# A change to a kernel

A Trainium2 kernel in raw Bass. Each change is traced through the code before it is run; then its result is given, and at the end why.

## The inputs

From the reference program:

~~~python
kernel_name = 'mk_prb_d1_jaxref_r4_a31bfd'
_drawn_inputs = setup_inputs
def setup_inputs(seed: int=0):
    np.random.seed(seed)
    _w = jnp.asarray
    def _L0_attn_setup():
        import jax, jax.numpy as jnp
        import numpy as np
        import math
        B, L, D_MODEL = (2, 512, 256)
        NUM_HEADS = 16
        FEATURE_DIM = 16
        HEAD_DIM = D_MODEL // NUM_HEADS
        EPS = 1e-12
        def taylor_exp(x):
            d = x.shape[-1]
            r2 = math.sqrt(2.0)
            rd = math.sqrt(d)
            rrd = math.sqrt(rd)
            x2 = (x[..., :, None] * x[..., None, :]).reshape(*x.shape[:-1], d * d) / r2
            ones = jnp.ones_like(x[..., :1])
            return jnp.concatenate([ones, x / rrd, x2 / rd], axis=-1)
        key = jax.random.key(seed)
        k0, k1, k2, k3, k4 = jax.random.split(key, 5)
        hidden_states = jax.random.normal(k0, (B, L, D_MODEL), dtype=jnp.float32)
        s = 1.0 / math.sqrt(D_MODEL)
        Wq = jax.random.normal(k1, (FEATURE_DIM * NUM_HEADS, D_MODEL), dtype=jnp.float32) * s
        Wk = jax.random.normal(k2, (FEATURE_DIM * NUM_HEADS, D_MODEL), dtype=jnp.float32) * s
        Wv = jax.random.normal(k3, (NUM_HEADS * HEAD_DIM, D_MODEL), dtype=jnp.float32) * s
        Wo = jax.random.normal(k4, (D_MODEL, NUM_HEADS * HEAD_DIM), dtype=jnp.float32) * s
        return {'hidden_states': hidden_states, 'Wq': Wq, 'Wk': Wk, 'Wv': Wv, 'Wo': Wo}
    _L0_attn_in = _L0_attn_setup()
    def _L0_ffn_setup():
        import jax, jax.numpy as jnp
        import numpy as np
        E = 8
        TOP_K = 2
        DIM = 256
        HID = 512
        key = jax.random.key(seed)
        k1, k2, k3, k4, k5 = jax.random.split(key, 5)
        s = 0.02
        x = jax.random.normal(k1, (2, 512, DIM), dtype=jnp.float32)
        Wg = jax.random.normal(k2, (DIM, E), dtype=jnp.float32) * s
        W1 = jax.random.normal(k3, (E, DIM, HID), dtype=jnp.float32) * s
        W2 = jax.random.normal(k4, (E, DIM, HID), dtype=jnp.float32) * s
        W3 = jax.random.normal(k5, (E, HID, DIM), dtype=jnp.float32) * s
        return {'x': x, 'Wg': Wg, 'W1': W1, 'W2': W2, 'W3': W3}
    _L0_ffn_in = _L0_ffn_setup()
    _d = {'L0_attn_hidden_states': _L0_attn_in['hidden_states'], 'L0_attn_Wq': _L0_attn_in['Wq'], 'L0_attn_Wk': _L0_attn_in['Wk'], 'L0_attn_Wv': _L0_attn_in['Wv'], 'L0_attn_Wo': _L0_attn_in['Wo'], 'L0_ffn_Wg': _L0_ffn_in['Wg'], 'L0_ffn_W1': _L0_ffn_in['W1'], 'L0_ffn_W2': _L0_ffn_in['W2'], 'L0_ffn_W3': _L0_ffn_in['W3']}
    _x0 = _d['L0_attn_hidden_states']
    _d['L0_attn_hidden_states'] = jax.random.normal(jax.random.fold_in(jax.random.key(seed), 1), (8, 512, 256), dtype=_x0.dtype)
    del _x0
    return _d
def setup_inputs(seed=0):
    import zlib
    import numpy as np
    out = dict(_drawn_inputs(seed))
    spreads = {}
    factors = {'L0_ffn_Wg': 3.884, 'L0_ffn_W1': 3.387, 'L0_ffn_W2': 3.356, 'L0_ffn_W3': 3.354}
    for name, (base, spread) in spreads.items():
        noise = np.random.default_rng([zlib.crc32(name.encode()), seed]).standard_normal(out[name].shape)
        drawn = base * np.exp(spread * noise) if base else spread * noise
        out[name] = jnp.asarray(drawn.astype(out[name].dtype))
    for name, factor in factors.items():
        out[name] = (out[name] * factor).astype(out[name].dtype)
    return out
~~~

## The kernel

This version passes the check below. Parts that the changes do not touch are left out, as marked.

~~~python
from contextlib import ExitStack
import concourse.bass as bass
from concourse import mybir
P = 128
NTOK = 4096
D = 256
NB = NTOK // P
NBATCH = 8
NE = 8
HID = 512
H = 16
NT = 2 * NB + NE - 1
NEG = -3.0e38
HA = 17
GR = 4
XW = D + NE + 8
VW = D + NE
PAIRS = 2 * NTOK // NBATCH
SPARE = 2 * NTOK
LAST = NBATCH - 1
NQ = 4 * NBATCH
UNITS = 9
WARM = 36
MOVES = 64
W12_WITH = {(1, 1): 0, (1, 2): 1, (2, 1): 2, (2, 2): 3, (3, 1): 4, (3, 2): 5, (4, 1): 6, (4, 2): 7, (7, 0): 8}
W12_LOW_WITH = {(1, 2): 0, (1, 3): 1, (2, 2): 2, (2, 3): 3, (3, 2): 4, (3, 3): 5, (4, 2): 6, (4, 3): 7, (7, 2): 8}
F32 = mybir.dt.float32
BF16 = mybir.dt.bfloat16
F32R = mybir.dt.float32r
I32 = mybir.dt.int32
U32 = mybir.dt.uint32
ALU = mybir.AluOpType
ACT = mybir.ActivationFunctionType
AX = mybir.AxisListType
PARTS = ((0, 0), (0, 1), (1, 0))
def slot_a(n):
    return [("C", 0, 0)] if n == 0 else []
def slot_b(n):
    b, qd = divmod(n, 4)
    if qd == 0:
        steps = [("T", b, 0), ("c", b, 2)]
    elif b == LAST:
        steps = [("o", b - 1, qd - 1)] if qd < 3 else []
    elif qd == 1:
        steps = [("x", b + 1, 0), ("x", b + 1, 1)]
    elif qd == 2:
        steps = [("c", b + 1, 0)]
    else:
        steps = [("o", b - 1, 0)] if b else []
    return steps + ([("t", (n - 1) // 4, (n - 1) % 4)] if n else []) + ([("G", 0, 0)] if n == NQ - 1 else [])
def slot_c(n):
    b, qd = divmod(n, 4)
    if qd == 0:
        return [("c", b, 3)] + ([("y", b - 1, 1)] if b else []) + [("r", b, 0)]
    if b == LAST:
        return [("y", b, 0)] if qd == 3 else []
    if qd == 3:
        return ([("o", b - 1, 1)] if b else []) + [("y", b, 0), ("C", b + 1, 0)]
    return ([("c", b + 1, 1)] if qd == 1 else []) + [("v", b + 1, 2 * qd - 2), ("v", b + 1, 2 * qd - 1)]
def sends_after(n, m):
    b, qd = divmod(n, 4)
    if m == 2:
        return None
    i = 3 * qd + min(m, 2) - (3 if b == LAST else 4)
    if b == LAST and i >= 5:
        return {5: (b, 5, 7), 6: (b, 7, 8)}.get(i)
    return (b, i, i + 1) if 0 <= i < 8 else None
FIRST = (("x", 0, 0), ("x", 0, 1), ("c", 0, 1), ("c", 0, 0), *(("v", 0, i) for i in range(4)))
END = (("t", LAST, 3), ("y", LAST, 1), ("o", LAST, 0), ("o", LAST, 1))
def made(b, k):
    return 4 * b + (2 - k if k < 2 else k + 1)
def misc_uses():
    table, used = {}, [0, 0, 0]
    steps = list(FIRST)
    for n in range(NQ):
        steps += slot_a(n) + slot_b(n) + slot_c(n)
    for i, key in enumerate(steps + list(END)):
        used[i % 3] += 1
        table[key] = (i % 3, used[i % 3])
    return table, used
def build(nc, x, wqk, wv, wo, w12, w3, out):
    with ExitStack() as ctx:
        s = {}
        def signals(*names):
            for n in names:
                s[n] = ctx.enter_context(nc.semaphore(n))
        org = -(-nc.sbuf_base // 64) * 64
        room = (nc.sbuf_usable_end - org) // 32 * 8
        class Region:
            def __init__(self, lo, hi):
                self.at, self.hi = lo, hi
            def take(self, name, words, dt=F32, shape=None):
                lo, self.at = self.at, self.at + -(-words // 8) * 8
                assert self.at <= self.hi, (name, self.at, self.hi)
                n = words * 2 if dt == BF16 else words
                t = nc.alloc_sbuf_tensor_at(name, [P, n], dt, offset=org + 4 * lo)[:, :]
                if shape is None:
                    return t
                dims = "abcdef"[:len(shape)]
                return t.rearrange(f"p ({' '.join(dims)}) -> p {' '.join(dims)}", **dict(zip(dims, shape)))
        keep = Region(0, 344)
        ident = keep.take("ident", P)
        glist = keep.take("glist", 72, I32)
        texp = keep.take("texp", 72, I32)
        pidx = keep.take("pidx", 2, I32)
        pf = keep.take("pf", 2)
        warm = keep.take("warm", 1)
        ids_i = keep.take("ids_i", 32, I32)
        minus = keep.take("minus", 4)
        A0 = room - 49152
        B0, D0, E0 = A0 + 8192, A0 + 16384, A0 + 32768
        W3h = Region(A0, B0).take("w3h", 8192, F32R, (NE * 4, D))
        W3l = Region(B0, D0).take("w3l", 8192, F32R, (NE * 4, D))
        W3r = Region(B0, D0).take("w3r", 8192, F32, (NE * 4, D))
        W12h = Region(D0, E0).take("w12h", 16384, F32R, (NE * 4, HID))
        W12l = Region(E0, room).take("w12l", 16384, F32R, (NE * 4, HID))
        W12r = Region(E0, room).take("w12r", 16384, F32, (NE * 4, HID))
        banks = ctx.enter_context(nc.psum_tensor("banks", [P, 8, 512], F32))
        rm = Region(344, A0)
        xg = rm.take("xg", GR * XW, F32, (GR, XW))
        xgh = rm.take("xgh", 256, F32R, (2, P))
# ... lines 122 to 131 left out
        CT = rq.take("CT", 16, F32, (4, 4))
# ... lines 133 to 137 left out
        cum = rq.take("cum", 72, F32, (NE + 1, NE))
        gap = rq.take("gap", 64, F32, (NBATCH, NE))
        cb = rq.take("cb", NE)
        off = rq.take("off", NE)
        sel = rq.take("sel", 64, F32, (NBATCH, NE))
        cumt = rq.take("cumt", NE)
        gapt = rq.take("gapt", NE)
        rown = rq.take("rown", P)
        lists = rq.take("lists", P)
        def w3_hi(n, e):
            return Region(A0 + 1024 * n, A0 + 1024 * e)
        def w3_lo(n, e):
            return Region(B0 + 1024 * n, B0 + 1024 * e)
        def w12_hi(n):
            return Region(D0 + 1024 * n, D0 + 1024 * n + 1024)
        def w12_lo(n):
            return Region(E0 + 1024 * n, E0 + 1024 * n + 1024)
        rg = [w3_hi(2 * g, 2 * g + 2) for g in range(2)]
        Q2 = [rg[g].take(f"Q2{g}", 2048, F32R, (2, 2, 512)) for g in range(2)]
# ... lines 157 to 168 left out
        gt8 = rr.take("gt8", 64, F32, (NE, NE))
        step8 = rr.take("step8", 64, F32, (NBATCH, NE))
        iota = rr.take("iota", P)
        i128 = rr.take("i128", 32)
        ge8 = rr.take("ge8", 64, F32, (NE, NE))
        L = rr.take("L", 32, F32, (4, NE))
# ... lines 175 to 214 left out
        xs_d = nc.dram_tensor("xs_scr", (SPARE + P, XW), F32, kind="Internal").ap()
# ... lines 216 to 226 left out
        MISC, USED = misc_uses()
        def done(e, *key):
            m, n = MISC[key]
            e.wait_ge(s[f"m{m}"], n)
        def release(i, *key):
            i.then_inc(s[f"m{MISC[key][0]}"], 1)
        def bank(*key):
            return banks[:, 5 + MISC[key][0], :]
        def bb(ap, n=NB):
            return ap.unsqueeze(2).to_broadcast([P, n, NE])
        def be(ap, n=NB):
            return ap.unsqueeze(1).to_broadcast([P, n, NE])
        def unit(n):
            return slice(2 * n, 2 * n + 2)
        def rows(n):
            return slice(4 * n, 4 * n + 4)
        def x_landed(e, b):
            e.wait_ge(s[f"d_x{b % 4}"], 16 * (b // 4 + (b % 4 != 0)))
        def out_sent(e, b):
            e.wait_ge(s[f"d_o{b % 4}"], 32 * (b // 4 + 1))
        def move_q(e, b, g, h):
            done(e, "c", b, 2 * g)
            for r in range(4):
                to, of = 32 * r + 16 * (1 - h), 32 * r + 16 * h
                e.dma_start(Q2[g][to:to + 16, h].bitcast(F32), Q2[g][of:of + 16, h].bitcast(F32)).then_inc(s[f"d_q{g}{h}"], 16)
        def move_k(e, b, g, h):
            done(e, "c", b, 2 * g + 1)
            for r in range(4):
                to, of = 32 * r + 16 * (1 - h), 32 * r + 16 * h
                e.dma_start(K2[to:to + 16, g, h, :].bitcast(F32), Kt[of:of + 16, :].bitcast(F32)).then_inc(s[f"d_k{g}{h}"], 16)
        def sync_program(e):
            for i in (0, 2):
                e.dma_start(xa[0][:, i, :], xin[0][:, i, :]).then_inc(s[f"d_xc{i}"], 16)
            e.dma_start(wqk_r[:], wqk).then_inc(s["d_wqk"], 16)
            e.wait_ge(s["d_wqk"], 16)
            e.dma_start(wo_r[:], wo).then_inc(s["d_wo"], 16)
            e.dma_start(xa[1][:], xin[1]).then_inc(s["d_x1"], 16)
            e.wait_ge(s["d_x1"], 16)
            def store_out(b, h):
                done(e, "o", b, h)
                e.dma_start(ores[b][:, 2 * h:2 * h + 2, :], xa[b % 4][:, 2 * h:2 * h + 2, :]).then_inc(s[f"d_o{b % 4}"], 16)
            def load_w12(n):
                e.dma_start(W12r[:, unit(n), :], w12[:, unit(n), :]).then_inc(s[f"d_w{n}"], 16)
            def load_w3(n):
                e.dma_start(W3r[:, rows(n), :], w3[:, rows(n), :]).then_inc(s[f"d_t{n}"], 16)
            move_q(e, 0, 0, 0)
            move_k(e, 0, 0, 1)
            move_q(e, 0, 0, 1)
            for b in (2, 3):
                e.dma_start(xa[b][:], xin[b]).then_inc(s[f"d_x{b}"], 16)
            e.wait_ge(s["c_z"], 2)
            e.dma_start(xs_d[SPARE:SPARE + P, :], zero[:]).then_inc(s["d_z"], 16)
            e.dma_start(out[NTOK:NTOK + P, :], zero[:, 0:D]).then_inc(s["d_z"], 16)
            for b in range(NBATCH):
                for h in range(2):
                    move_q(e, b, 1, h)
                for h in range(2):
                    move_k(e, b, 1, h)
                if b == 0:
                    e.wait_ge(s["v_wa"], 3)
                if b < 4:
                    load_w12(2 * b)
                if b == LAST:
                    e.wait_ge(s["p_qk"], 4 * NBATCH)
                    load_w12(11)
                if b < LAST:
                    for h in range(2):
                        move_k(e, b + 1, 0, h)
                    for h in range(2):
                        move_q(e, b + 1, 0, h)
                if b:
                    store_out(b - 1, 0)
                if b == LAST - 1:
                    e.wait_ge(s["p_v"], 4 * NBATCH)
                    load_w12(9)
                if b == LAST:
                    load_w12(12)
                if b:
                    store_out(b - 1, 1)
                if b < 4:
                    load_w12(2 * b + 1)
                if b:
                    out_sent(e, b - 1)
                    if b + 3 < NBATCH:
                        e.dma_start(xa[(b + 3) % 4][:], xin[b + 3]).then_inc(s[f"d_x{(b + 3) % 4}"], 16)
                if b == 5:
                    load_w12(8)
                elif b == 6:
                    load_w12(10)
            e.wait_ge(s["d_g1"], 16)
            e.wait_ge(s["p_av"], NQ)
            for n in range(4):
                load_w3(n)
            load_w12(13)
            e.wait_ge(s["p_t"], NQ)
            for n in range(4, 6):
                load_w3(n)
            store_out(LAST, 0)
            store_out(LAST, 1)
            done(e, "G", 0, 0)
            e.wait_ge(s["v_te"], 1)
            for n in range(6, 8):
                load_w3(n)
            e.wait_ge(s["p_o"], 2 * NBATCH)
            load_w12(14)
            out_sent(e, LAST)
            load_w12(15)
            e.wait_ge(s["d_sc"], 16 * NT)
        def gpsimd_program(e):
            def root(b):
                u = b % 2
                e.wait_ge(s["v_ve"], b + 1)
                e.tensor_tensor(sm[:, u, 1, :], sm[:, u, 0, :], minus[:], ALU.pow).then_inc(s["g_rt"], 1)
            e.memset(ones[:], 1.0).then_inc(s["c_ones"], 1)
            e.wait_ge(s["c_ones"], 1)
            e.affine_select(out=ident[:], in_=ones[:], pattern=[[-1, P]], compare_op=ALU.is_equal, fill=0.0,
                            base=0, channel_multiplier=1).then_inc(s["c_id"], 1)
            e.iota(pidx[:, 0:1], pattern=[[0, 1]], base=0, channel_multiplier=1).then_inc(s["c_p"], 1)
            e.iota(iota_i[:], pattern=[[1, P]], base=0, channel_multiplier=0).then_inc(s["c_iota"], 1)
            e.iota(ids_i[:], pattern=[[P, NB]], base=0, channel_multiplier=1).then_inc(s["c_ids"], 1)
# ... lines 347 to 362 left out
            e.wait_ge(s["c_const"], 2)
            e.tensor_scalar(i8m[:], i8, -8.0, None, ALU.add).then_inc(s["c_const"], 1)
            e.affine_select(out=gt8[:], in_=ones[:, 0:64].rearrange("p (i j) -> p i j", j=NE), pattern=[[1, NE], [-1, NE]],
                            compare_op=ALU.is_gt, fill=0.0, base=0, channel_multiplier=0).then_inc(s["c_const"], 1)
            e.affine_select(out=ge8[:], in_=ones[:, 0:64].rearrange("p (i j) -> p i j", j=NE), pattern=[[1, NE], [-1, NE]],
                            compare_op=ALU.is_ge, fill=0.0, base=0, channel_multiplier=0).then_inc(s["c_const"], 1)
            e.tensor_scalar(i128[:], iota[:, 0:32], 128.0, None, ALU.mult).then_inc(s["c_const"], 1)
            e.tensor_scalar(dummy[:], iota[:], float(SPARE), None, ALU.add).then_inc(s["c_const"], 1)
            for u in range(2):
                e.memset(xb[u][:, :, D + NE:XW], 0.0).then_inc(s["c_const"], 1)
# ... lines 373 to 375 left out
            def number(b):
                e.wait_ge(s["c_ids"], 1)
                e.wait_ge(s["c_const"], 9)
                if b >= 2:
                    e.wait_ge(s[f"d_xs{b % 2}"], 128 * (b // 2))
                e.tensor_copy(xb[b % 2][:, :, D + NE].bitcast(I32), ids_i[:, 4 * b:4 * b + 4]).then_inc(s["g_id"], 1)
                e.wait_ge(s["g_id"], b + 1)
            def send(b, i0, i1):
# ... lines 384 to 388 left out
                for i in range(i0, i1):
                    k, blk = divmod(i, 4)
                    e.indirect_dma_start(xs_d, bass.IndirectOffsetOnAxis(slots[:, k, 4 * b + blk:4 * b + blk + 1].bitcast(U32), 0),
                                         xb[b % 2][:, blk, :], None).then_inc(s[f"d_xs{b % 2}"], 16)
            def mask(n):
                b, qd = divmod(n, 4)
                for m, (v, sq) in enumerate(((T0[n % 2][:, :, 0:P], 2), (T1[:, :, 0:P], 4), (T2[:, :, 0:P], 6), (T2[:, :, P:2 * P], 6))):
                    if m == 2 and qd == 2 and b < NBATCH - 2:
                        root(b + 2)
                    e.wait_ge(s["a_s"], 6 * n + sq)
# ... lines 399 to 402 left out
            def gather(t):
                if t >= GR:
                    e.wait_ge(s["v_xw"], t - GR + 1)
                    e.wait_ge(s["p_gt"], t - GR + 1)
                e.indirect_dma_start(xg[:, t % GR, :], None, xs_d,
                                     bass.IndirectOffsetOnAxis(glist[:, t:t + 1].bitcast(U32), 0)).then_inc(s[f"d_g{t % GR}"], 16)
            def scatter(t):
                e.wait_ge(s["v_yo"], t + 1)
                if t == 0:
                    for b in range(4, NBATCH):
                        out_sent(e, b)
                    e.wait_ge(s["d_z"], 32)
                else:
                    e.wait_ge(s["d_sc"], 16 * t)
                e.indirect_dma_start(out, bass.IndirectOffsetOnAxis(xw[:, t % 4, NE:NE + 1].bitcast(U32), 0), yo[:, t % 2, :], None,
                                     compute_op=ALU.add).then_inc(s["d_sc"], 16)
            root(1)
            for n in range(NQ):
                mask(n)
            done(e, "G", 0, 0)
            e.wait_ge(s["p_s"], 6 * NQ)
            e.wait_ge(s["d_xs0"], 512)
            e.wait_ge(s["d_xs1"], 512)
# ... lines 426 to 432 left out
        def scalar_program(e):
# ... lines 434 to 436 left out
            def squares0(n):
                for h in range(2):
                    e.wait_ge(s["p_s"], 6 * n + h + 1)
                    if n >= 2 and h == 0:
                        e.wait_ge(s["p_av"], n - 1)
                    e.activation(T0[n % 2][:, 2 * h:2 * h + 2, :], banks[:, 2 * h:2 * h + 2, :], ACT.Square, scale=0.25,
                                 bias=1.0).then_inc(s["a_s"], 1)
            def squares1(n):
                for h in range(2):
                    e.wait_ge(s["p_s"], 6 * n + h + 3)
                    if n and h == 0:
                        e.wait_ge(s["p_av"], n)
                    e.activation(T1[:, 2 * h:2 * h + 2, :], banks[:, 2 * h:2 * h + 2, 0:384], ACT.Square, scale=0.25,
                                 bias=1.0).then_inc(s["a_s"], 1)
            def squares2(n):
                for h in range(2):
                    e.wait_ge(s["p_s"], 6 * n + h + 5)
                    e.activation(T2[:, 2 * h:2 * h + 2, :], banks[:, 2 * h:2 * h + 2, P:512], ACT.Square, scale=0.25,
                                 bias=1.0).then_inc(s["a_s"], 1)
            def step(kind, b, k):
                if kind == "x":
                    e.wait_ge(s["p_x"], 2 * b + k + 1)
                    if b:
                        e.wait_ge(s["p_qk"], 4 * b)
                    e.activation(xTh[:, k, :], bank("x", b, k), ACT.Copy).then_inc(s["a_xh"], 1)
                elif kind == "c":
                    e.wait_ge(s["p_qk"], made(b, k))
                    g = k // 2
                    both = bank("c", b, k).unsqueeze(1).to_broadcast([P, 2, 512])
                    if k % 2 == 0:
                        e.activation(Q2[g][:, :, 0, :], both, ACT.Copy).then_inc(s["a_qh"], 1)
                    else:
                        e.activation(K2[:, g], both, ACT.Copy).then_inc(s["a_kh"], 1)
                elif kind == "C":
                    e.wait_ge(s["p_c"], b + 1)
                    if b:
                        e.wait_ge(s["p_ct"], b)
                    else:
                        e.wait_ge(s["c_cs0"], 1)
                    release(e.activation(Cs[:, :, 0:HA], bank("C", b, 0)[:, 0:4 * HA].rearrange("p (r c) -> p r c", r=4),
                                         ACT.Copy), "C", b, 0)
                elif kind == "y":
                    e.wait_ge(s["p_y"], 2 * b + k + 1)
                    if b:
                        e.wait_ge(s["p_o"], 2 * b)
                    e.activation(yTh[:, k, :], bank("y", b, k), ACT.Copy).then_inc(s["a_yt"], 1)
            def exponent(b):
                e.wait_ge(s["v_d"], b + 1)
                e.activation(gx[:, 0, :], gx[:, 0, :], ACT.Exp).then_inc(s["a_ex"], 1)
            def w12_high(n):
                e.wait_ge(s[f"d_w{n}"], 16)
                e.activation(W12h[:, unit(n), :], W12r[:, unit(n), :], ACT.Copy).then_inc(s["a_wh"], 1)
            def w3_high(n):
                e.wait_ge(s[f"d_t{n}"], 16)
                e.activation(W3h[:, rows(n), :], W3r[:, rows(n), :], ACT.Copy).then_inc(s["a_th"], 1)
            e.wait_ge(s["d_wqk"], 16)
            e.activation(Wqh[:], wqk_r[:], ACT.Copy).then_inc(s["a_wa"], 1)
            for item in FIRST[0:2]:
                step(*item)
            e.wait_ge(s["d_wv"], 16)
            e.activation(Wvh[:], wv_r[:], ACT.Copy).then_inc(s["a_wa"], 1)
            for item in FIRST[2:]:
                step(*item)
            move_k(e, 0, 0, 0)
            e.wait_ge(s["d_wo"], 16)
            e.activation(Woh[:], wo_r[:], ACT.Copy).then_inc(s["a_wa"], 1)
            for n in range(NQ):
                b, qd = divmod(n, 4)
                squares0(n)
                for item in slot_a(n):
                    step(*item)
                if qd == 0 and b:
                    exponent(b)
                squares1(n)
                if n == 0:
                    exponent(0)
                for item in slot_b(n):
                    step(*item)
                squares2(n)
                for item in slot_c(n):
                    step(*item)
                if (b, qd) in W12_WITH:
                    u = W12_WITH[b, qd]
                    if u == 8:
                        e.wait_ge(s["p_x"], 2 * NBATCH - 2)
                        e.wait_ge(s["d_xs0"], 512)
                    w12_high(u)
            def expert_x(t):
                e.wait_ge(s["p_gt"], t + 1)
                if t:
                    e.wait_ge(s["p_g"], t)
                e.activation(xgh[:], banks[:, 4, 0:256].rearrange("p (k n) -> p k n", k=2), ACT.Copy).then_inc(s["a_gt"], 1)
            def high_s(t):
                e.wait_ge(s["p_st"], t + 1)
                if t:
                    e.wait_ge(s["p_yo"], t)
                e.activation(sTh[:], banks[:, 5, :], ACT.Copy).then_inc(s["a_st"], 1)
            e.activation(warm[:, 0:1], pf[:, 0:1], ACT.Silu)
            expert_x(0)
            step("y", LAST, 1)
            e.wait_ge(s["d_xs1"], 512)
            e.wait_ge(s["d_z"], 32)
            w12_high(UNITS)
            for t in range(NT + 1):
# ... lines 541 to 549 left out
                if t + 1 < NE:
                    if t == 0:
                        e.wait_ge(s["p_av"], NQ)
                    w3_high(t + 1)
                u = UNITS + 1 + t
                if u < 16:
                    if u == 13:
                        e.wait_ge(s["p_y"], 2 * NBATCH)
                    elif u == 14:
                        e.wait_ge(s["p_o"], 2 * NBATCH)
                    w12_high(u)
        def vector_program(e):
            count = {"v_rt": 0, "v_M": 0, "v_d": 0, "v_slots": 0, "v_te": 0, "v_cw": 0, "v_li": 0,
                     "v_nt": 0}
            def then(instruction, name="v_rt"):
                count[name] += 1
                instruction.then_inc(s[name], 1)
                e.wait_ge(s[name], count[name])
            def sums(b):
                u = b % 2
                if b:
                    x_landed(e, b)
                for t in range(4):
                    if b == 0:
                        e.wait_ge(s[f"d_xc{t}"], 16)
                    e.bn_stats(st6[:, u, t, :], xa[b % 4][:, t, :]).then_inc(s["v_bn"], 1)
            def variance(b):
                u = b % 2
                e.wait_ge(s["v_bn"], 4 * b + 4)
                for t in range(4):
                    e.bn_aggr(mv[:, u, t, :], st6[:, u, t, :]).then_inc(s["v_ag"], 1)
                e.wait_ge(s["v_ag"], 4 * b + 4)
                e.tensor_scalar(sm[:, u, 0, :], mv[:, u, :, 1], 1e-5, None, ALU.add).then_inc(s["v_ve"], 1)
            def rsqrt(b):
                u = b % 2
                v, r, a = sm[:, u, 0, :], sm[:, u, 1, :], sm[:, u, 2, :]
                e.wait_ge(s["g_rt"], b + 1)
                then(e.scalar_tensor_tensor(a, v, -0.5, r, ALU.mult, ALU.mult), "v_nt")
                then(e.tensor_tensor(a, a, r, ALU.mult), "v_nt")
                then(e.scalar_tensor_tensor(r, a, 1.5, r, ALU.add, ALU.mult), "v_nt")
            def norm_x(b):
                u = b % 2
                if b >= 2:
                    e.wait_ge(s["p_x"], 2 * (b - 2) + 2)
                    e.wait_ge(s[f"d_xs{u}"], 128 * (b // 2))
                for t in range(4):
                    e.tensor_scalar(xb[u][:, t, 0:D], xa[b % 4][:, t, :], mv[:, u, t, 0:1], sm[:, u, 1, t:t + 1],
                                    ALU.subtract, ALU.mult).then_inc(s["v_xn"], 1)
            def w_low(n, lo, raw, hi):
                e.wait_ge(s["a_wa"], n)
                e.tensor_tensor(lo[:], raw[:], hi[:].bitcast(F32), ALU.subtract).then_inc(s["v_wa"], 1)
            def w12_low(n):
                e.wait_ge(s["a_wh"], n + 1)
                e.tensor_tensor(W12l[:, unit(n), :], W12r[:, unit(n), :], W12h[:, unit(n), :].bitcast(F32),
                                ALU.subtract).then_inc(s["v_wl"], 1)
            def w3_low(n):
                e.wait_ge(s["a_th"], n + 1)
                e.tensor_tensor(W3l[:, rows(n), :], W3r[:, rows(n), :], W3h[:, rows(n), :].bitcast(F32),
                                ALU.subtract).then_inc(s["v_tl"], 1)
            def copy_yw(n):
                e.wait_ge(s["p_av"], n + 1)
                if n >= 2:
                    e.wait_ge(s["p_t"], n - 1)
                done(e, "T", n // 4, 0)
                e.tensor_tensor(yw[n % 2].rearrange("p (i m) -> p i m", i=4), banks[:, 4, :].rearrange("p (i m) -> p i m", i=4),
                                CT[:, n % 4, :].unsqueeze(2).to_broadcast([P, 4, P]), ALU.add).then_inc(s["v_yw"], 1)
            def normalise(b, qd):
# ... lines 617 to 619 left out
                e.wait_ge(s["p_t"], n + 1)
                e.tensor_scalar(rd[:, u], y4[:, :, :, 16], 2e-12, None, ALU.add).then_inc(s["v_rd"], 1)
                e.wait_ge(s["v_rd"], 2 * n + 1)
                e.reciprocal(rd[:, u], rd[:, u]).then_inc(s["v_rd"], 1)
# ... lines 624 to 629 left out
            def step(kind, b, k):
                if kind == "x":
                    e.wait_ge(s["a_xh"], 2 * b + k + 1)
                    release(e.tensor_tensor(xTl[:, k, :], bank("x", b, k), xTh[:, k, :].bitcast(F32), ALU.subtract), "x", b, k)
                elif kind == "c" and k % 2 == 0:
                    g = k // 2
                    e.wait_ge(s["a_qh"], 2 * b + g + 1)
                    release(e.tensor_tensor(Q2[g][:, :, 1, :], bank("c", b, k).unsqueeze(1).to_broadcast([P, 2, 512]),
                                            Q2[g][:, :, 0, :].bitcast(F32), ALU.subtract), "c", b, k)
                elif kind == "c":
                    g = k // 2
                    e.wait_ge(s["a_kh"], 2 * b + g + 1)
                    if 2 * b + g:
                        for h in range(2):
                            e.wait_ge(s[f"d_k{1 - g}{h}"], MOVES * (b + g))
                    release(e.tensor_tensor(Kt[:], bank("c", b, k), K2[:, g, 0, :].bitcast(F32), ALU.subtract), "c", b, k)
                elif kind == "v":
                    e.wait_ge(s["p_v"], 4 * b + k + 1)
                    e.wait_ge(s["c_one"], 2)
                    if b >= 2:
                        e.wait_ge(s["p_av"], 4 * (b - 1))
                    e.tensor_copy(L[:, k, :], bank("v", b, k)[:, D:VW]).then_inc(s["v_rt"], 1)
                    count["v_rt"] += 1
                    i = e.tensor_copy(vau[b % 2][:, k, :, 0:16], bank("v", b, k)[:, 0:D].rearrange("p (h c) -> p h c", c=16))
                    release(i, "v", b, k)
                elif kind == "T":
                    e.wait_ge(s["p_ct"], b + 1)
                    if b:
                        e.wait_ge(s["v_yw"], 4 * b)
                    i = e.tensor_copy(CT[:], bank("T", b, 0)[:, 0:P].rearrange("p (q i) -> p q i", q=4)[:, :, 0:4])
                    release(i, "T", b, 0)
                elif kind == "t":
                    normalise(b, k)
                elif kind == "G":
                    e.wait_ge(s["p_gl"], 1)
                    release(e.tensor_copy(glist[:], bank("G", 0, 0)[:, 0:72]), "G", 0, 0)
                elif kind == "y":
                    e.wait_ge(s["a_yt"], 2 * b + k + 1)
                    release(e.tensor_tensor(yTl[:, k, :], bank("y", b, k), yTh[:, k, :].bitcast(F32), ALU.subtract), "y", b, k)
                elif kind == "o":
                    e.wait_ge(s["p_o"], 2 * b + k + 1)
                    xr = xa[b % 4][:, 2 * k:2 * k + 2, :]
                    release(e.tensor_tensor(xr, bank("o", b, k).rearrange("p (i c) -> p i c", i=2), xr, ALU.add), "o", b, k)
            def top(b, k):
                e.wait_ge(s["v_rt"], count["v_rt"])
                e.wait_ge(s["c_const"], 9)
                then(e.tensor_reduce(m12[:, k], L[:], AX.X, ALU.max))
                then(e.tensor_tensor(eq[:], L[:], bb(m12[:, k], 4), ALU.is_equal))
                then(e.tensor_tensor(eq[:], eq[:], be(i8m[:], 4), ALU.mult))
                then(e.tensor_reduce(ix[:], eq[:], AX.X, ALU.min))
                then(e.tensor_tensor(oh[:, k], be(i8m[:], 4), bb(ix[:], 4), ALU.is_equal))
                if k == 0:
                    then(e.scalar_tensor_tensor(L[:], oh[:, 0], NEG, L[:], ALU.mult, ALU.add))
            def both(b):
                if b:
                    e.wait_ge(s["p_rk"], b)
                then(e.tensor_tensor(Mb[:].rearrange("p (b e) -> p b e", e=NE), oh[:, 0], oh[:, 1], ALU.add), "v_M")
                then(e.tensor_tensor(gx[:, 0, :], m12[:, 1], m12[:, 0], ALU.subtract), "v_d")
            def gates(b):
                w = xb[b % 2][:, :, D:D + NE]
                e.wait_ge(s["a_ex"], b + 1)
                then(e.tensor_scalar(gx[:, 1, :], gx[:, 0, :], 1.0, None, ALU.add))
                then(e.reciprocal(gx[:, 1, :], gx[:, 1, :]))
                then(e.tensor_tensor(gx[:, 2, :], gx[:, 0, :], gx[:, 1, :], ALU.mult))
                then(e.tensor_tensor(w, oh[:, 0], bb(gx[:, 1, :], 4), ALU.mult))
                then(e.tensor_tensor(eq[:], oh[:, 1], bb(gx[:, 2, :], 4), ALU.mult))
                then(e.tensor_tensor(w, w, eq[:], ALU.add), "v_cw")
            def places(b):
                o = bank("r", b, 0)
                e.wait_ge(s["p_rk"], b + 1)
                then(e.tensor_copy(cb[:], o[:, 4 * NE:5 * NE]))
                then(e.tensor_tensor(sel[:], gt8[:], be(cb[:], NE), ALU.mult))
                then(e.tensor_reduce(off[:], sel[:], AX.X, ALU.add))
                release(e.tensor_tensor(rk[:], o[:, 0:4 * NE].rearrange("p (b e) -> p b e", e=NE), be(off[:], 4), ALU.add), "r", b, 0)
                then(e.tensor_tensor(cum[:, b + 1, :], cum[:, b, :], cb[:], ALU.add))
                then(e.scalar_tensor_tensor(gap[:, b, :], off[:], float(PAIRS * b), cum[:, b, :], ALU.add, ALU.subtract))
                done(e, "r", b, 0)
            def place_rows(b):
                for k in range(2):
                    then(e.tensor_tensor(eq[:], oh[:, k], rk[:], ALU.mult))
                    then(e.tensor_reduce(sf[:, k, :], eq[:], AX.X, ALU.add))
                then(e.tensor_scalar(slots[:, :, 4 * b:4 * b + 4], sf[:], float(PAIRS * b), None, ALU.add), "v_slots")
            def tiles():
                then(e.tensor_tensor(c32[:], cum[:, NBATCH, :].unsqueeze(2).to_broadcast([P, NE, 32]),
                                     i128[:].unsqueeze(1).to_broadcast([P, NE, 32]), ALU.is_gt))
                then(e.tensor_reduce(tl[:], c32[:], AX.X, ALU.add))
                then(e.tensor_scalar(tl[:], tl[:], 1.0, None, ALU.max))
                then(e.tensor_tensor(ge8[:], ge8[:], be(tl[:], NE), ALU.mult))
                then(e.tensor_reduce(end[:], ge8[:], AX.X, ALU.add))
                then(e.tensor_tensor(tl[:], end[:], tl[:], ALU.subtract))
            def tile_starts():
                then(e.tensor_scalar(rk[:, 0, :], end[:], pf[:, 0:1], None, ALU.is_le))
                then(e.tensor_reduce(of[:, 0:1], rk[:, 0, :], AX.X, ALU.add))
                then(e.tensor_scalar(of[:, 0:1], of[:, 0:1], 7.0, None, ALU.min))
                then(e.tensor_scalar(rk[:, 1, :], i8, of[:, 0:1], None, ALU.is_equal))
                then(e.tensor_tensor(rk[:, 2, :], rk[:, 1, :], tl[:], ALU.mult))
                then(e.tensor_reduce(of[:, 1:2], rk[:, 2, :], AX.X, ALU.add))
                then(e.tensor_scalar(of[:, 1:2], of[:, 1:2], -128.0, pf[:, 1:2], ALU.mult, ALU.add))
                then(e.tensor_scalar(rown[:], iota[:], of[:, 1:2], None, ALU.add))
            def tile_gaps():
                then(e.tensor_tensor(sel[:], cum[:, 1:NE + 1, :], be(rk[:, 1, :], NE), ALU.mult))
                then(e.tensor_reduce(cumt[:], sel[:], AX.X, ALU.add))
                then(e.tensor_copy(step8[:, 0:1, :], gap[:, 0:1, :]))
                then(e.tensor_tensor(step8[:, 1:NE, :], gap[:, 1:NE, :], gap[:, 0:NE - 1, :], ALU.subtract))
                then(e.tensor_tensor(sel[:], step8[:], be(rk[:, 1, :], NE), ALU.mult))
                then(e.tensor_reduce(gapt[:], sel[:], AX.X, ALU.add))
            def tile_rows(h):
                half = slice(64 * h, 64 * h + 64)
                c64 = cmp[:, 0:64, :]
                then(e.tensor_tensor(c64, rown[:, half].unsqueeze(2).to_broadcast([P, 64, 7]),
                                     cumt[:, 0:7].unsqueeze(1).to_broadcast([P, 64, 7]), ALU.is_ge))
                then(e.tensor_tensor(c64, c64, gapt[:, 1:8].unsqueeze(1).to_broadcast([P, 64, 7]), ALU.mult))
                then(e.tensor_reduce(part[:, half], c64, AX.X, ALU.add))
            def all_rows():
                then(e.scalar_tensor_tensor(lists[:], rown[:], gapt[:, 0:1], dummy[:], ALU.add, ALU.subtract))
                then(e.tensor_tensor(lists[:], lists[:], part[:], ALU.add))
                then(e.scalar_tensor_tensor(lists[:], rown[:], cumt[:, NE - 1:NE], lists[:], ALU.is_lt, ALU.mult))
                then(e.tensor_tensor(lists[:], lists[:], dummy[:], ALU.add), "v_li")
            def expert_ends():
                then(e.tensor_tensor(cmp[:], iota[:, 0:72].unsqueeze(2).to_broadcast([P, 72, 7]),
                                     end[:, 0:7].unsqueeze(1).to_broadcast([P, 72, 7]), ALU.is_ge))
            def experts():
                then(e.tensor_reduce(tf[:], cmp[:], AX.X, ALU.add))
                then(e.tensor_copy(texp[:], tf[:]), "v_te")
            e.memset(banks[:, 4, :], 0.0).then_inc(s["c_b4"], 1)
            e.wait_ge(s["c_p"], 1)
            then(e.tensor_copy(pf[:, 0:1], pidx[:, 0:1]))
            then(e.tensor_scalar(pf[:, 1:2], pf[:, 0:1], 128.0, None, ALU.mult))
            sums(0)
            variance(0)
            rsqrt(0)
            norm_x(0)
            w_low(1, Wql, wqk_r, Wqh)
            for item in FIRST:
                step(*item)
                if item == ("x", 0, 1):
                    w_low(2, Wvl, wv_r, Wvh)
            sums(1)
            variance(1)
            def before_b(n):
                b, qd = divmod(n, 4)
                if n == 0:
                    rsqrt(1)
                    norm_x(1)
                    top(0, 0)
                    top(0, 1)
                    both(0)
                elif qd == 0:
                    gates(b)
                elif n == NQ - 3:
                    tiles()
                elif n == NQ - 2:
                    tile_rows(0)
                elif qd == 1 and b < LAST:
                    places(b)
                    place_rows(b)
                elif qd == 2 and b < NBATCH - 2:
                    variance(b + 2)
                elif qd == 3 and b < LAST:
                    top(b + 1, 1)
            def after_b(n):
                b, qd = divmod(n, 4)
                if n == NQ - 3:
                    tile_starts()
                elif n == NQ - 2:
                    tile_rows(1)
                elif n == NQ - 1:
                    expert_ends()
                elif n == 0:
                    gates(0)
                elif qd == 0 and b < LAST:
                    norm_x(b + 1)
                if qd == 2 and (b, qd) in W12_LOW_WITH:
                    w12_low(W12_LOW_WITH[b, qd])
            def after_c(n):
                b, qd = divmod(n, 4)
                if n == 0:
                    w_low(3, Wol, wo_r, Woh)
                elif qd == 1 and b < NBATCH - 2:
                    sums(b + 2)
                elif qd == 2 and b < LAST:
                    top(b + 1, 0)
                    if b < NBATCH - 2:
                        rsqrt(b + 2)
                elif qd == 3 and b < LAST:
                    both(b + 1)
                elif n == NQ - 4:
                    places(LAST)
                    place_rows(LAST)
                elif n == NQ - 3:
                    tile_gaps()
                elif n == NQ - 2:
                    all_rows()
                elif n == NQ - 1:
                    experts()
                if qd == 3 and (b, qd) in W12_LOW_WITH:
                    w12_low(W12_LOW_WITH[b, qd])
            for n in range(NQ):
                if n:
                    copy_yw(n - 1)
                for item in slot_a(n):
                    step(*item)
                before_b(n)
                for item in slot_b(n):
                    step(*item)
                after_b(n)
                for item in slot_c(n):
                    step(*item)
                after_c(n)
            copy_yw(NQ - 1)
            step("t", LAST, 3)
            def expert_x(t):
                e.wait_ge(s["a_gt"], t + 1)
                e.tensor_tensor(xgl[:], banks[:, 4, 0:256].rearrange("p (k n) -> p k n", k=2), xgh[:].bitcast(F32),
                                ALU.subtract).then_inc(s["v_gt"], 1)
                e.wait_ge(s[f"d_g{t % GR}"], 16 * (t // GR + 1))
                if t >= 4:
                    e.wait_ge(s["d_sc"], 16 * (t - 3))
                e.tensor_copy(xw[:, t % 4, :], xg[:, t % GR, D:XW]).then_inc(s["v_xw"], 1)
            def low_s(t):
                e.wait_ge(s["a_st"], t + 1)
                e.tensor_tensor(sTl[:], banks[:, 5, :], sTh[:].bitcast(F32), ALU.subtract).then_inc(s["v_st"], 1)
            def weigh_y(t):
                expert = e.value_load(texp[0:1, t:t + 1], min_val=0, max_val=NE - 1)
                e.wait_ge(s["p_yo"], t + 1)
                e.wait_ge(s["v_xw"], t + 1)
                if t >= 2:
                    e.wait_ge(s["d_sc"], 16 * (t - 1))
                e.tensor_scalar(yo[:, t % 2, :], banks[:, 6 + t % 2, 0:256], xw[:, t % 4, bass.ds(expert, 1)], None,
                                ALU.mult).then_inc(s["v_yo"], 1)
            expert_x(0)
            step("y", LAST, 1)
            w12_low(UNITS)
            step("o", LAST, 0)
            for t in range(NT + 1):
                if t >= 1:
                    low_s(t - 1)
                if t < NT:
                    e.wait_ge(s["a_si"], t + 1)
                    e.wait_ge(s["p_g"], t + 1)
                    e.tensor_tensor(hs[:], banks[:, 2 * (t % 2) + 1, :], hs[:], ALU.mult).then_inc(s["v_mu"], 1)
                if t + 1 < NT:
                    expert_x(t + 1)
                if t == 0:
                    step("o", LAST, 1)
                    w3_low(0)
                if t + 1 < NE:
                    w3_low(t + 1)
                if UNITS + 1 + t < 16:
                    w12_low(UNITS + 1 + t)
                if t >= 1:
                    weigh_y(t - 1)
        def tensor_program(e):
            def scores(n, part):
# ... lines 884 to 889 left out
                for j, (jm, c0, w) in enumerate(jobs):
                    for p in range(2):
                        for r in range(4):
                            if j == 0 and p == 0 and r % 2 == 0 and n + part:
                                e.wait_ge(s["a_s"], 6 * n + 2 * part + r // 2 - 1)
                            rr = slice(32 * r, 32 * r + 32)
                            i = e.matmul(banks[:, r, c0:c0 + w], K2[rr, g, h, jm * P:(jm + 1) * P], Q2[g][rr, h, p, 512 - w:512],
                                         start=(p == 0), stop=(p == 1))
                            if j == len(jobs) - 1 and p == 1 and r % 2:
                                i.then_inc(s["p_s"], 1)
            def attend(n):
# ... lines 901 to 904 left out
                if n:
                    e.wait_ge(s["v_yw"], n)
                else:
                    e.wait_ge(s["c_b4"], 1)
                for jm, w, v, mk in ((0, 512, T0[n % 2], 1), (1, 384, T1, 2), (3, 128, T2[:, :, 0:P], 3),
# ... lines 910 to 915 left out
            def step(kind, b, k):
# ... lines 917 to 924 left out
                elif kind == "c":
                    e.wait_ge(s["v_wa"], 1)
                    for j in range(2):
                        e.wait_ge(s["a_xh"], 2 * b + j + 1)
                        for q, (ai, wi) in enumerate(PARTS):
                            if q == 2:
                                done(e, "x", b, j)
                            i = e.matmul(o, (Wqh, Wql)[wi][:, j, k * P:(k + 1) * P], (xTh, xTl)[ai][:, j, :],
                                         start=(j == 0 and q == 0), stop=(j == 1 and q == 2))
                    i.then_inc(s["p_qk"], 1)
                elif kind == "v":
# ... lines 936 to 938 left out
                    for j in range(2):
                        for q, (ai, wi) in enumerate(PARTS):
                            i = e.matmul(o[:, 0:VW], (xTh, xTl)[ai][:, j, k * P:(k + 1) * P], (Wvh, Wvl)[wi][:, j, :],
                                         start=(j == 0 and q == 0), stop=(j == 1 and q == 2))
                    i.then_inc(s["p_v"], 1)
                elif kind == "C":
# ... lines 945 to 968 left out
                elif kind == "o":
# ... lines 970 to 972 left out
                    for t in range(2):
                        for j in range(2):
                            for q, (ai, wi) in enumerate(PARTS):
                                i = e.matmul(o[:, t * D:(t + 1) * D], (yTh, yTl)[ai][:, j, (2 * k + t) * P:(2 * k + t + 1) * P],
                                             (Woh, Wol)[wi][:, j, :], start=(j == 0 and q == 0), stop=(j == 1 and q == 2))
                    i.then_inc(s["p_o"], 1)
                elif kind == "r":
# ... lines 980 to 989 left out
            def free(key):
                m, n = MISC[key]
                if n > 1:
                    e.wait_ge(s[f"m{m}"], n - 1)
            e.wait_ge(s["c_id"], 1)
            for _ in range(WARM):
                e.transpose(banks[:, 0, 0:P], ident[:], ident[:])
            for item in FIRST:
                step(*item)
            for n in range(NQ):
                scores(n, 0)
                if n:
                    attend(n - 1)
                for item in slot_a(n):
                    step(*item)
                scores(n, 1)
                for item in slot_b(n):
                    step(*item)
                scores(n, 2)
                for item in slot_c(n):
                    step(*item)
            attend(NQ - 1)
            step("t", LAST, 3)
            def transpose_g(t):
                e.wait_ge(s[f"d_g{t % GR}"], 16 * (t // GR + 1))
                if t:
                    e.wait_ge(s["v_gt"], t)
                for k in range(2):
                    i = e.transpose(banks[:, 4, k * P:(k + 1) * P], xg[:, t % GR, k * P:(k + 1) * P], ident[:])
                i.then_inc(s["p_gt"], 1)
            expert = {}
            def up(t, m):
                e.wait_ge(s["v_gt"], t + 1)
                if t >= 2:
                    e.wait_ge(s["a_si" if m == 0 else "v_mu"], t - 1)
                for k in range(2):
                    for n, (a, w) in enumerate(((xgh, W12h), (xgh, W12l), (xgl, W12h))):
                        i = e.matmul(banks[:, 2 * (t % 2) + m, :], a[:, k, :], w[:, bass.ds(expert[t] * 4 + (2 * k + m), 1), :],
                                     start=(k == 0 and n == 0), stop=(k == 1 and n == 2))
                i.then_inc(s["p_h" if m == 0 else "p_g"], 1)
            def transpose_s(t):
                e.wait_ge(s["v_mu"], t + 1)
                if t:
                    e.wait_ge(s["v_st"], t)
                for k in range(4):
                    i = e.transpose(banks[:, 5, k * P:(k + 1) * P], hs[:, k * P:(k + 1) * P], ident[:])
                i.then_inc(s["p_st"], 1)
            def down(t):
                for n, (a, w) in enumerate(((sTh, W3h), (sTh, W3l), (sTl, W3h))):
# ... lines 1039 to 1044 left out
                    for k in range(4):
                        i = e.matmul(banks[:, 6 + t % 2, 0:256], a[:, k * P:(k + 1) * P], w[:, bass.ds(expert[t] * 4 + k, 1), :],
                                     start=(k == 0 and n == 0), stop=(k == 3 and n == 2))
                i.then_inc(s["p_yo"], 1)
            def expert_of(t):
                expert[t] = e.value_load(texp[0:1, t:t + 1], min_val=0, max_val=NE - 1)
                if t < NE:
                    e.wait_ge(s["v_wl"], 2 * t + 2)
            transpose_g(0)
            step("y", LAST, 1)
            e.wait_ge(s["v_te"], 1)
            e.wait_ge(s["a_s"], 6 * NQ)
            expert_of(0)
            up(0, 0)
            step("o", LAST, 0)
            up(0, 1)
            transpose_g(1)
            step("o", LAST, 1)
            for t in range(1, NT + 1):
                if t < NT:
# ... lines 1065 to 1083 left out
def kernel(L0_attn_hidden_states, L0_attn_Wq, L0_attn_Wk, L0_attn_Wv, L0_attn_Wo,
# ... lines 1085 to 1088 left out
    def rows(a):
        a = np.asarray(a)
        return a.reshape(2, P, a.shape[1]).transpose(1, 0, 2)
    def stacked(w):
        return w.reshape(D, 2, 2, 4, 16).transpose(0, 1, 3, 2, 4).reshape(D, 2, P)
    wq, wk, wv, wo = (np.asarray(w).T for w in (L0_attn_Wq, L0_attn_Wk, L0_attn_Wv, L0_attn_Wo))
    wqk = np.stack([stacked(wq), stacked(wk)], axis=2).reshape(D, 512)
# ... lines 1096 to 1103 left out
    }
    arrays = {k: np.ascontiguousarray(v) for k, v in arrays.items()}
    nc = bacc.Bacc("TRN2", target_bir_lowering=False, num_devices=1)
    args = [nc.dram_tensor(k, v.shape, mybir.dt.from_np(v.dtype), kind="ExternalInput").ap()
            for k, v in arrays.items()]
    args.append(nc.dram_tensor("out", (NTOK + P, D), F32, kind="ExternalOutput").ap())
    build(nc, *args)
    r = run_bass_kernel_spmd(nc, [arrays], core_ids=[0])
    return r.results[0]["out"][:NTOK].reshape(8, 512, D)
~~~

## The check

Each version is built for the chip and then run in the instruction-level simulator with its race detector on. The run must end, and the outputs must be finite and agree with the reference within bounds. A version can fail by a data race, a semaphore race, a deadlock, NaN or inf, wrong values, a read of memory that it has not written, or a refusal by the build. The simulator fills memory that was never written with NaN and refuses most reads of bytes that still belong to an earlier tile. The race detector takes semaphore waits and drains, with what follows from them, as order. Queue order serves between TensorE's matmuls and transposes, except in the row-tile case below; on another engine it does not order a compute instruction's write after an earlier compute instruction's read, whatever the distance. It also counts as data races, when nothing orders them, two engines on one PSUM bank and 32-partition quadrant, reads included; two matmuls from different row tiles of one tiling mode into one bank and quadrant; and two Pool instructions in which different Q7 cores both read or both write the same 16 partitions, the cores being counted from each operand's start partition. A wait on an engine's compute instruction covers its earlier compute instructions. Most reads of SBUF or PSUM bytes last written under another tensor's name are refused, padding included.

## Change 1, to the kernel above

~~~diff
--- before.py
+++ after.py
@@ -23,7 +23,7 @@
 WARM = 36
 MOVES = 64
 W12_WITH = {(1, 1): 0, (1, 2): 1, (2, 1): 2, (2, 2): 3, (3, 1): 4, (3, 2): 5, (4, 1): 6, (4, 2): 7, (7, 0): 8}
-W12_LOW_WITH = {(1, 2): 0, (1, 3): 1, (2, 2): 2, (2, 3): 3, (3, 2): 4, (3, 3): 5, (4, 2): 6, (4, 3): 7, (7, 2): 8}
+W12_LOW_WITH = {(1, 2): 0, (1, 3): 1, (2, 2): 2, (2, 3): 3, (3, 2): 4, (3, 3): 5, (4, 2): 6, (4, 3): 7}
 F32 = mybir.dt.float32
 BF16 = mybir.dt.bfloat16
 F32R = mybir.dt.float32r
@@ -44,7 +44,7 @@
     elif qd == 1:
         steps = [("x", b + 1, 0), ("x", b + 1, 1)]
     elif qd == 2:
-        steps = [("c", b + 1, 0)]
+        steps = [("c", b + 1, 1)]
     else:
         steps = [("o", b - 1, 0)] if b else []
     return steps + ([("t", (n - 1) // 4, (n - 1) % 4)] if n else []) + ([("G", 0, 0)] if n == NQ - 1 else [])
@@ -56,19 +56,22 @@
         return [("y", b, 0)] if qd == 3 else []
     if qd == 3:
         return ([("o", b - 1, 1)] if b else []) + [("y", b, 0), ("C", b + 1, 0)]
-    return ([("c", b + 1, 1)] if qd == 1 else []) + [("v", b + 1, 2 * qd - 2), ("v", b + 1, 2 * qd - 1)]
+    return ([("c", b + 1, 0)] if qd == 1 else []) + [("v", b + 1, 2 * qd - 2), ("v", b + 1, 2 * qd - 1)]
 def sends_after(n, m):
     b, qd = divmod(n, 4)
     if m == 2:
         return None
-    i = 3 * qd + min(m, 2) - (3 if b == LAST else 4)
+    k = 3 * qd + min(m, 2)
+    if k == 0:
+        return (b - 1, 7, 8) if b else None
+    i = k - (3 if b == LAST else 5)
     if b == LAST and i >= 5:
         return {5: (b, 5, 7), 6: (b, 7, 8)}.get(i)
     return (b, i, i + 1) if 0 <= i < 8 else None
-FIRST = (("x", 0, 0), ("x", 0, 1), ("c", 0, 1), ("c", 0, 0), *(("v", 0, i) for i in range(4)))
+FIRST = (("x", 0, 0), ("x", 0, 1), ("c", 0, 0), ("c", 0, 1), *(("v", 0, i) for i in range(4)))
 END = (("t", LAST, 3), ("y", LAST, 1), ("o", LAST, 0), ("o", LAST, 1))
 def made(b, k):
-    return 4 * b + (2 - k if k < 2 else k + 1)
+    return 4 * b + k + 1
 def misc_uses():
     table, used = {}, [0, 0, 0]
     steps = list(FIRST)
@@ -291,9 +294,9 @@
                     load_w12(11)
                 if b < LAST:
                     for h in range(2):
+                        move_q(e, b + 1, 0, h)
+                    for h in range(2):
                         move_k(e, b + 1, 0, h)
-                    for h in range(2):
-                        move_q(e, b + 1, 0, h)
                 if b:
                     store_out(b - 1, 0)
                 if b == LAST - 1:
@@ -782,11 +785,15 @@
                     tile_rows(0)
                 elif qd == 1 and b < LAST:
                     places(b)
-                    place_rows(b)
-                elif qd == 2 and b < NBATCH - 2:
-                    variance(b + 2)
+                elif qd == 2:
+                    if b < NBATCH - 2:
+                        variance(b + 2)
+                    if (b, qd) in W12_LOW_WITH:
+                        w12_low(W12_LOW_WITH[b, qd])
                 elif qd == 3 and b < LAST:
                     top(b + 1, 1)
+                    if b < NBATCH - 2:
+                        rsqrt(b + 2)
             def after_b(n):
                 b, qd = divmod(n, 4)
                 if n == NQ - 3:
@@ -799,8 +806,10 @@
                     gates(0)
                 elif qd == 0 and b < LAST:
                     norm_x(b + 1)
-                if qd == 2 and (b, qd) in W12_LOW_WITH:
-                    w12_low(W12_LOW_WITH[b, qd])
+                elif qd == 1 and b < LAST:
+                    place_rows(b)
+                if n == NQ - 2:
+                    w12_low(8)
             def after_c(n):
                 b, qd = divmod(n, 4)
                 if n == 0:
@@ -809,8 +818,6 @@
                     sums(b + 2)
                 elif qd == 2 and b < LAST:
                     top(b + 1, 0)
-                    if b < NBATCH - 2:
-                        rsqrt(b + 2)
                 elif qd == 3 and b < LAST:
                     both(b + 1)
                 elif n == NQ - 4:
@@ -830,7 +837,10 @@
                 for item in slot_a(n):
                     step(*item)
                 before_b(n)
-                for item in slot_b(n):
+                items = slot_b(n)
+                if n % 4 in (0, 2) and n // 4 < LAST:
+                    items = [i for i in items if i[0] != "c"] + [i for i in items if i[0] == "c"]
+                for item in items:
                     step(*item)
                 after_b(n)
                 for item in slot_c(n):
~~~

### Trace

1. The hunks, in order.
   - `W12_LOW_WITH` loses key (7, 2).
   - `slot_b` at qd 2 now has `("c", b+1, 1)`, and `slot_c` at qd 1 has `("c", b+1, 0)`. This touches Q2[0], K2[:, 0], Kt, p_qk and the rotating banks 5 to 7.
   - `sends_after` shifts the sends one place later. This touches d_xs0 and d_xs1.
   - `FIRST` swaps c 0 and c 1, and `made` follows.
   - Sync issues `move_q(b+1, 0)` before `move_k(b+1, 0)`.
   - Vector: `place_rows` goes to after_b at qd 1, `w12_low` to before_b at qd 2, and `rsqrt(b+2)` to before_b at qd 3. `w12_low(8)` becomes explicit at NQ-2. The "c" items of slot_b come last at qd 0 and 2 of batches before LAST.

2. p_qk counts. TensorE issues c(b+1,0) in slot_c of n = 4b+1, c(b+1,1) in slot_b of 4b+2, c(b+1,2) in slot_b of 4b+4 and c(b+1,3) in slot_c of 4b+4. For batch 1 the increments reach 5, 6, 7, 8, and `made(1,k)` = 4+k+1 gives the same. In FIRST, c(0,0) gives 1 and c(0,1) gives 2, equal to `made(0,0)` and `made(0,1)`. `a_qh` and `a_kh` count 2b+g+1 separately for Q and K, so the swap leaves them alone.

3. Rotating banks. `misc_uses` builds its table from the same lists TensorE walks, so c 0 and c 1 merely exchange positions. Before use n of a bank `free` waits `m >= n - 1`, so the releases of one m semaphore stay in order whichever engine makes them.

4. Is Q2[0] still being read when ScalarE writes it one slot earlier, in slot_c of n = 4b+1? Just before, `squares2(n)` waits `p_s` up to 6n+6, which covers every score matmul through n. The g/h lines of `scores` are left out. In the old code, however, `K2[:, 0]` was written at this very place, and each matmul reads K2 and Q2 with the same g. A later reader of g = 0 would therefore have been a reader of the K2 just overwritten. For n = 5, p_s 36 holds before c(2,0) writes. The old moves into Q2[0] fed those scores. The write is ordered.

5. K2[:, 0] is written later, at 4b+2, and its next readers on TensorE are the scores of 4b+4. Kt: c(b+1,1) waits `d_k10` and `d_k11` for 64·(b+1). Those come from `move_k(b, 1, h)`, four DMAs of 16 each per h, issued earlier on Sync. At b = 0 that is 64 each. c(1,3) then waits d_k0h for 128, the second batch of g = 0 moves. The DMA page makes the full increment the evidence of landing, and these waits ask for full totals.

6. Could Sync's new order stall? `move_q(b+1,0)` waits c(b+1,0), released by VectorE in slot_c of 4b+1. `move_k(b+1,0)` then waits c(b+1,1), released at 4b+2. The waits arrive in program order. At the start, `move_q(0,0,0)`, `move_k(0,0,1)` and `move_q(0,0,1)` wait on c(0,0), c(0,1) and c(0,0), all in FIRST. Later loads still follow both moves.

7. VectorE's reordered slot_b. At n = 4 the list T(1), c(1,2), t(0,3) becomes T, t, c. TensorE still issues c, then t, and the two occupy neighbouring positions, hence different banks. t's bank needs only its previous use, three positions earlier, released before T. t(0,3) needs `v_yw`, given by `copy_yw(3)` at the top of n = 4. ScalarE's c needs p_qk and not VectorE, so a_qh arrives. At n = 6, c(2,1) follows t(1,1) likewise. The next use of c's bank waits for c's release, which depends on TensorE's t but on no TensorE step at or after that use. No cycle arises, and VectorE reads each bank only after a_qh or a_kh, so ScalarE's reading of it is over.

8. `sends_after` by hand. For b < LAST, k = 5 (qd 1, m 3) gives i = 0, k = 11 gives i = 6, and k = 0 of the next batch gives (b-1, 7, 8). At b = 0, k = 0 gives None. At LAST, k = 0 gives (6, 7, 8), k = 3 to 7 give i = 0 to 4, k = 8 gives (5, 7) and k = 9 gives (7, 8). Every batch sends eight, so d_xs0 and d_xs1 end at 4·8·16 = 512, as the waits ask.

9. Does the late send 7 close a cycle with `norm_x`? `norm_x(2)` in after_b(4) waits d_xs0 128, whose last 16 come from the send after mask(4), m 0. That mask needs a_s 26, from `squares0(4)`. Squares0(4) needs scores(4,0) and attend(2), neither of which needs VectorE beyond what precedes slot_b of 4. At the end, `w12_high(8)` waits d_xs0 512 after slot_c(28), and send (6,7) follows mask(28), m 0, which needs only squares0(28), earlier on ScalarE. The opening lines of `send` are left out; its printed DMA takes slots and xb rows of batch b-1, long made. xb is not rewritten early: `norm_x` waits for the full count, and `gates` of that batch comes after it on VectorE.

10. `place_rows(b)` after slot_b of 4b+1. `places(b)` ends with `done(e, "r", b, 0)`, so rk is settled. oh is next overwritten by top(b+1, 0) in after_c(4b+2). The x steps in between touch xTl. The unprinted part of `normalise` cannot be inspected. First send i = 0 waits at m 3 of 4b+1. By then GpSimd needs VectorE only through after_b(4b+1), which needs masks through 4b, already issued.

11. `rsqrt(b+2)` at 4b+3 waits g_rt b+3. `root(b+2)` is issued in mask(4b+2) at m 2 and waits v_ve b+3 from `variance(b+2)`, before_b(4b+2). Its reader `norm_x(b+2)` runs in after_b(4b+4), behind the v_nt waits. The last case is b = 5: batch 7 is rooted in mask(22), refined at 23 and read at 24.

12. `w12_low` at before_b of n = 6, 10, 14, 18 needs a_wh 1, 3, 5, 7. `W12_WITH` makes units 0, 2, 4, 6 at the end of n = 5, 9, 13, 17 on ScalarE, one n earlier. Unit 2's load follows c(1,3) on Sync, well before n = 9. The odd units stay in after_c. Unit 8: at n = 30 before_b takes `tile_rows(0)`, and after_b runs `tile_rows(1)` then `w12_low(8)`, as the old key did. Each low is done once, in order, so v_wl keeps its counts.

13. Weighing. No fault was found. The riskiest new access is ScalarE's earlier write of Q2[0] at slot_c of 4b+1, closed by `e.wait_ge(s["p_s"], 6 * n + h + 5)` in squares2. Next is the late send 7, closed by norm_x's d_xs wait with no cycle. Remaining doubt lies in the unprinted lines of `scores`, `send` and `normalise`. The forecast is a pass.

Verdict before the run: it passes the check (chance of passing: 88 in 100).

### Result

The version passed the check. It also gave the right result on a Trainium2 chip.

## Why change 1 passed

A near version deadlocked:

~~~text
DeadlockException: Deadlock detected!
simulate(): machine quiescent with 6 timeline(s) still parked — deadlock:
  Core 0: PE is stuck at I-11645 (EventSemaphore, just before kernel.py:1035): v_wl (Sem196) is 15 and must be >= 16. Everything found on this core that adds to it has run; DVE I-5229 (TensorTensor, kernel.py:606) is the last in program order.
  Core 0: PL is stuck at I-1625 (EventSemaphore, just before kernel.py:420): v_yo (Sem225) is 6 and must be >= 7. DVE I-5300 (TensorScalarPtr, kernel.py:866) would add 1, but comes 11 instructions after I-5279, where DVE is stuck; 64 more instructions would add to it.
[cut]
~~~

From that version to this one:

~~~diff
--- before.py
+++ after.py
@@ -24,5 +24,5 @@
 MOVES = 64
 W12_WITH = {(1, 1): 0, (1, 2): 1, (2, 1): 2, (2, 2): 3, (3, 1): 4, (3, 2): 5, (4, 1): 6, (4, 2): 7, (7, 0): 8}
-W12_LOW_WITH = {(1, 2): 0, (1, 3): 1, (2, 2): 2, (2, 3): 3, (3, 2): 4, (3, 3): 5, (4, 2): 6, (4, 3): 7, (7, 2): 8}
+W12_LOW_WITH = {(1, 2): 0, (1, 3): 1, (2, 2): 2, (2, 3): 3, (3, 2): 4, (3, 3): 5, (4, 2): 6, (4, 3): 7}
 F32 = mybir.dt.float32
 BF16 = mybir.dt.bfloat16
@@ -809,4 +809,6 @@
                 elif qd == 1 and b < LAST:
                     place_rows(b)
+                if n == NQ - 2:
+                    w12_low(8)
             def after_c(n):
                 b, qd = divmod(n, 4)
~~~

The easiest place to break was the low half of `W12` unit 8. The change moves the lookup `if (b, qd) in W12_LOW_WITH` from `after_b` into the branch `elif qd == 2` of `before_b`. At n = 30 (batch 7, qd 2) that branch is never tried, because `elif n == NQ - 2:` comes first and takes `tile_rows(0)`. The lookup in `after_c` serves only qd 3. The key `(7, 2): 8` would thus have no caller.

The near version kept that key and lacked an explicit call. Its `w12_low` calls were units 0 to 7, `w12_low(UNITS)` for 9, and 10 to 15: 15 in all. `expert_of(7)` waits `e.wait_ge(s["v_wl"], 2 * t + 2)`, that is 16. The message says the same: `v_wl` "is 15 and must be >= 16", with every found adder run. `v_yo` at 6 is the stall passed on.

Here `if n == NQ - 2:` followed by `w12_low(8)` in `after_b` brings the increments to 16, after `tile_rows(1)` as before. Dropping the key only removes a dead entry.

The rule is from the code and the message: a semaphore wait needs every increment it counts. Neither that wait nor the increments it counts depend on the routing, so this stall would bind on a chip too (not run); the passing version did run there.

The trace in hindsight. The forecast was right. Step 12 decided it: it saw that at n = 30 `before_b` takes `tile_rows(0)` and that `after_b` then runs `w12_low(8)`, once and in order. It did not total the increments; they are 8 + 1 + 1 + 6 = 16, the value `expert_of(7)` needs. Step 13 ranked the Q2[0] write above this place, though the near run broke here.



Steps 4, 9 and 10 leaned partly on unseen lines of `scores`, `send` and `normalise`; the passing run leaves no fault of the tested kinds there in the simulator. The chip run gave the right result as well.

To carry over. When a table-driven call moves into another branch of an if/elif chain, walk every key of the table through the chain, the last trip included, and total the increments against the largest wait on their semaphore.
